# A change to a kernel

A Trainium2 kernel in raw Bass. Each change is traced through the code before it is run; then its result is given, and at the end why.

## The reference

~~~python
import numpy as np
import jax
import jax.numpy as jnp
def _softmax(x, axis=-1):
    return jax.nn.softmax(x, axis=axis)
def _gelu(x):
    return jax.nn.gelu(x, approximate=True)
def _silu(x):
    return jax.nn.silu(x)
def _sigmoid(x):
    return jax.nn.sigmoid(x)
def _layernorm(x, axis=-1, eps=1e-05):
    m = jnp.mean(x, axis=axis, keepdims=True)
    v = jnp.var(x, axis=axis, keepdims=True)
    return (x - m) / jnp.sqrt(v + eps)
def _scatter_add(tgt, idx, src, axis=0):
    return tgt.at[idx].add(src)
def _segment_sum(src, seg, n):
    return jax.ops.segment_sum(src, seg, n)
kernel_name = 'mk_recurrent_d1_jaxref_r8_88a42d'
def setup_inputs(seed: int=0):
    np.random.seed(seed)
    _w = jnp.asarray
    def _L0_attn_setup():
        import jax, jax.numpy as jnp
        import numpy as np
        B, S, M = (1, 256, 256)
        H, HKV, D = (32, 8, 64)
        SW = 128
        WAVELENGTH = 150000.0
        SCALE = D ** (-0.25)
        NEG = -1000000000.0
        def _cos_sin(seq_len, dtype):
            half = D // 2
            inv_freq = 1.0 / WAVELENGTH ** (jnp.arange(half, dtype=jnp.float32) * 2.0 / D)
            t = jnp.arange(seq_len, dtype=jnp.float32)
            freqs = t[:, None] * inv_freq[None, :]
            return (jnp.cos(freqs)[None, :, None, :].astype(dtype), jnp.sin(freqs)[None, :, None, :].astype(dtype))
        def _interleaved_rope(x, cos, sin):
            x_even = x[..., ::2]
            x_odd = x[..., 1::2]
            first = x_even * cos - x_odd * sin
            second = x_odd * cos + x_even * sin
            return jnp.stack([first, second], axis=-1).reshape(x.shape)
        key = jax.random.key(seed)
        ks = jax.random.split(key, 8)
        return {'hidden_states': jax.random.normal(ks[0], (B, S, M), jnp.float32), 'Wq': jax.random.normal(ks[1], (M, H, D), jnp.float32) * 0.02, 'bq': jnp.zeros((H, D), jnp.float32), 'Wk': jax.random.normal(ks[2], (M, HKV, D), jnp.float32) * 0.02, 'bk': jnp.zeros((HKV, D), jnp.float32), 'Wv': jax.random.normal(ks[3], (M, HKV, D), jnp.float32) * 0.02, 'bv': jnp.zeros((HKV, D), jnp.float32), 'Wo': jax.random.normal(ks[4], (H, D, M), jnp.float32) * 0.02, 'bo': jnp.zeros((M,), jnp.float32), 'sinks': jax.random.normal(ks[5], (H,), jnp.float32)}
    _L0_attn_in = _L0_attn_setup()
    def _L0_ffn_setup():
        import jax, jax.numpy as jnp
        import numpy as np
        FP8_MAX = 448.0
        SCALE_EPS = 1e-07
        key = jax.random.key(seed)
        k1, k2, k3 = jax.random.split(key, 3)
        in_f, out_f = (256, 256)
        x = jax.random.normal(k1, (4, 512, in_f), dtype=jnp.float32)
        w_fp32 = jax.random.normal(k2, (out_f, in_f), dtype=jnp.float32) * (1.0 / np.sqrt(in_f))
        weight = w_fp32.astype(jnp.float8_e4m3fn).astype(jnp.float32)
        weight_scale = jnp.ones((), dtype=jnp.float32)
        bound = 1.0 / np.sqrt(in_f)
        bias = jax.random.uniform(k3, (out_f,), dtype=jnp.float32, minval=-bound, maxval=bound)
        return {'x': x, 'weight': weight, 'weight_scale': weight_scale, 'bias': bias}
    _L0_ffn_in = _L0_ffn_setup()
    _d = {'L0_attn_hidden_states': _L0_attn_in['hidden_states'], 'L0_attn_Wq': _L0_attn_in['Wq'], 'L0_attn_bq': _L0_attn_in['bq'], 'L0_attn_Wk': _L0_attn_in['Wk'], 'L0_attn_bk': _L0_attn_in['bk'], 'L0_attn_Wv': _L0_attn_in['Wv'], 'L0_attn_bv': _L0_attn_in['bv'], 'L0_attn_Wo': _L0_attn_in['Wo'], 'L0_attn_bo': _L0_attn_in['bo'], 'L0_attn_sinks': _L0_attn_in['sinks'], 'L0_ffn_weight': _L0_ffn_in['weight'], 'L0_ffn_weight_scale': _L0_ffn_in['weight_scale'], 'L0_ffn_bias': _L0_ffn_in['bias']}
    _x0 = _d['L0_attn_hidden_states']
    _d['L0_attn_hidden_states'] = jax.random.normal(jax.random.fold_in(jax.random.key(seed), 1), (8, 512, 256), dtype=_x0.dtype)
    del _x0
    return _d
def reference(L0_attn_hidden_states, L0_attn_Wq, L0_attn_bq, L0_attn_Wk, L0_attn_bk, L0_attn_Wv, L0_attn_bv, L0_attn_Wo, L0_attn_bo, L0_attn_sinks, L0_ffn_weight, L0_ffn_weight_scale, L0_ffn_bias):
    def _L0_attn_ref(hidden_states, Wq, bq, Wk, bk, Wv, bv, Wo, bo, sinks):
        import jax, jax.numpy as jnp
        import numpy as np
        B, S, M = (1, 256, 256)
        H, HKV, D = (32, 8, 64)
        SW = 128
        WAVELENGTH = 150000.0
        SCALE = D ** (-0.25)
        NEG = -1000000000.0
        def _cos_sin(seq_len, dtype):
            half = D // 2
            inv_freq = 1.0 / WAVELENGTH ** (jnp.arange(half, dtype=jnp.float32) * 2.0 / D)
            t = jnp.arange(seq_len, dtype=jnp.float32)
            freqs = t[:, None] * inv_freq[None, :]
            return (jnp.cos(freqs)[None, :, None, :].astype(dtype), jnp.sin(freqs)[None, :, None, :].astype(dtype))
        def _interleaved_rope(x, cos, sin):
            x_even = x[..., ::2]
            x_odd = x[..., 1::2]
            first = x_even * cos - x_odd * sin
            second = x_odd * cos + x_even * sin
            return jnp.stack([first, second], axis=-1).reshape(x.shape)
        b, s, _ = hidden_states.shape
        groups = H // HKV
        q = jnp.einsum('bqm,muh->bquh', hidden_states, Wq) + bq
        k = jnp.einsum('bkm,mvh->bkvh', hidden_states, Wk) + bk
        v = jnp.einsum('bkm,mvh->bkvh', hidden_states, Wv) + bv
        cos, sin = _cos_sin(s, hidden_states.dtype)
        q = _interleaved_rope(q, cos, sin) * SCALE
        k = _interleaved_rope(k, cos, sin) * SCALE
        k = jnp.repeat(k, groups, axis=2)
        v = jnp.repeat(v, groups, axis=2)
        scores = jnp.einsum('bquh,bkuh->buqk', q, k)
        pos = jnp.arange(s)
        sw_mask = jnp.abs(pos[:, None] - pos[None, :]) <= SW
        scores = jnp.where(sw_mask[None, None, :, :], scores, NEG)
        sink_logits = jnp.broadcast_to(sinks[None, :, None, None], (b, H, s, 1))
        combined = jnp.concatenate([scores, sink_logits], axis=-1)
        probs = jax.nn.softmax(combined.astype(jnp.float32), axis=-1)
        attn = probs[..., :-1].astype(hidden_states.dtype)
        out = jnp.einsum('buqk,bkuh->bquh', attn, v)
        return jnp.einsum('bquh,uhm->bqm', out, Wo) + bo
    def _L0_ffn_ref(x, weight, weight_scale, bias):
        import jax, jax.numpy as jnp
        import numpy as np
        FP8_MAX = 448.0
        SCALE_EPS = 1e-07
        scale = jnp.maximum(jnp.max(jnp.abs(x)) / FP8_MAX, SCALE_EPS)
        x_q = (x / scale).astype(jnp.float8_e4m3fn).astype(jnp.float32)
        w = weight * weight_scale
        out = jnp.einsum('bsi,oi->bso', x_q, w) + bias
        return out
    x = L0_attn_hidden_states
    xn = _layernorm(x, axis=-1)
    s = _L0_attn_ref(xn, L0_attn_Wq, L0_attn_bq, L0_attn_Wk, L0_attn_bk, L0_attn_Wv, L0_attn_bv, L0_attn_Wo, L0_attn_bo, L0_attn_sinks)
    g = _silu(_L0_ffn_ref(xn, L0_ffn_weight, L0_ffn_weight_scale, L0_ffn_bias))
    x = x + s * g
    return x
_drawn_inputs = setup_inputs
def setup_inputs(seed=0):
    import zlib
    import numpy as np
    out = dict(_drawn_inputs(seed))
    spreads = {'L0_attn_bq': (0.0, 0.8),
     'L0_attn_bk': (0.0, 0.8),
     'L0_attn_bv': (0.0, 0.1),
     'L0_attn_bo': (0.0, 0.1)}
    factors = {'L0_attn_Wq': 2.981, 'L0_attn_Wk': 2.863, 'L0_attn_sinks': 8.0, 'L0_ffn_bias': 64.0}
    for name, (base, spread) in spreads.items():
        noise = np.random.default_rng([zlib.crc32(name.encode()), seed]).standard_normal(out[name].shape)
        drawn = base * np.exp(spread * noise) if base else spread * noise
        out[name] = jnp.asarray(drawn.astype(out[name].dtype))
    for name, factor in factors.items():
        out[name] = (out[name] * factor).astype(out[name].dtype)
    return out
~~~

## The kernel

This version passes the check below. Parts that the changes do not touch are left out, as marked.

~~~python
from contextlib import ExitStack
import numpy as np
import concourse.bass as bass
import concourse.mybir as mybir
F32 = mybir.dt.float32
F32R = mybir.dt.float32r
BF16 = mybir.dt.bfloat16
U32 = mybir.dt.uint32
ALU = mybir.AluOpType
ACT = mybir.ActivationFunctionType
AX = mybir.AxisListType
P = 128
BATCH, SEQ, M = 8, 512, 256
HEADS, KV, D = 32, 8, 64
GROUP = HEADS // KV
TILES = SEQ // P
KT = M // P
QW = GROUP * D
ROT = QW + D
PW = ROT + D
HW = 2 * D + 2
QKW = GROUP * HW + 3 * D
DV = D + 1
WINDOW = 128
WAVELENGTH = 150000.0
SCALE = D ** -0.25
LN_EPS = 1e-5
FP8_MAX, SCALE_EPS = 448.0, 1e-7
MASKED = -1e30
LOWEST = -3e38
EXPONENT_BITS = 0x7F800000
FP8_MIN_NORMAL = 2.0 ** -6
ROUND_TO_4_BITS = 1.5 * 2.0 ** 20
NP = 6
SIGMOID_LOWEST = -87.0
CHUNK = 1536
W_CHUNKS, O_CHUNKS = 2 * KT, 4
N_CHUNKS = W_CHUNKS + O_CHUNKS + 1
BLOCKS = [[k for k in (t - 1, t + 1, t) if 0 <= k < TILES] for t in range(TILES)]
FIRST = [sum(len(b) for b in BLOCKS[:t]) for t in range(TILES + 1)]
CUT = [sum(len(b) - 1 for b in BLOCKS[:t]) for t in range(TILES + 1)]
NB, NCUT = FIRST[-1], CUT[-1]
def at(eng, sem, per, step, k):
    if isinstance(step, int) and per * step + k <= 0:
        return
    eng.wait_ge(sem, step * per + k)
def stand_apart(eng, passed):
    eng.sem_inc(passed, 1)
def back(step, q, n):
    return (step, q - n) if q >= n else (step - 1, q - n + TILES)
def of_group(tensor, group, width):
    return tensor[:, group * width:(group + 1) * width] if isinstance(group, int) else \
        tensor[:, bass.ds(group * width, width)]
def filling(k, q):
    return (k + 2) * TILES + q if k is not None and k < 0 else None
def run_steps(eng, step, first):
# ... lines 57 to 59 left out
    with eng.Fori(0, BATCH) as n:
        for k in (0, 1):
            step(n * KV + k, k, (k + 2, k + 1, k, (k - 1) % KV), n, k)
        with eng.Fori(1, KV // 2 - 1) as pair:
            for k in (0, 1):
                g = pair * 2 + k
                step(n * KV + g, k, (g + 2, g + 1, g, g - 1), n, k + 2, pair - 1)
        for k in (KV - 2, KV - 1):
            step(n * KV + k, k % 2, ((k + 2) % KV, (k + 1) % KV, k, k - 1), n, k)
def gated_window_attention(nc, x, w_qkv, b_qkv, w_o, b_o, sinks, w_ffn, w_scale, b_ffn, rope_cos, rope_sin, out):
    x_t = x.rearrange("b (t p) m -> b p t m", p=P)
    out_t = out.rearrange("b (t p) m -> b p t m", p=P)
    with ExitStack() as ctx:
        def sb(name, shape, dt):
            return ctx.enter_context(nc.sbuf_tensor(name, shape, dt))
        w_hi = sb("w_hi", [P, KT, KV * PW], F32R)
        w_lo = sb("w_lo", [P, KT, KV * PW], F32R)
        wo_hi = sb("wo_hi", [P, KV * KT * M], F32R)
        wo_lo = sb("wo_lo", [P, KV * KT * M], F32R)
        ffn_hi = sb("ffn_hi", [P, KT * M], F32R)
        ffn_lo = sb("ffn_lo", [P, KT * M], F32R)
        bias = sb("bias", [P, KV * PW], F32)
        ffn_bias = sb("ffn_bias", [P, M], F32)
        bo_row = sb("bo_row", [1, 2 * M], F32)
        cos = sb("cos", [P, TILES, D], F32)
        sin = sb("sin", [P, TILES, D], F32)
        neg_sink = sb("neg_sink", [P, HEADS], F32)
        scale_w = sb("scale_w", [P, 1], F32)
        ident = sb("ident", [P, P], F32)
        ident_r = sb("ident_r", [P, P], F32R)
        ident_b = sb("ident_b", [P, P], BF16)
        ones = sb("ones", [1, P], F32)
        mask = sb("mask", [P, 3 * P], F32)
        eps = sb("eps", [P, TILES], F32)
        minus_half = sb("minus_half", [P, TILES], F32)
        x_in = sb("x_in", [P, TILES, M], F32)
# ... lines 96 to 102 left out
        ffn_e = sb("ffn_e", [P, 2, M], F32)
# ... lines 104 to 131 left out
        oT_hi = sb("oT_hi", [P, 2, KT * P], F32R)
        oT_lo = sb("oT_lo", [P, 2, KT * P], F32R)
        def bank(name):
            return ctx.enter_context(nc.psum_tensor(name, [P, 512], F32))
# ... lines 136 to 138 left out
        acc = [bank(f"acc{i}") for i in range(2)]
        pv = pv_bank[:, 0:GROUP * DV].rearrange("p (h d) -> p h d", h=GROUP)
        def sem(name):
            return ctx.enter_context(nc.semaphore(name))
# ... lines 143 to 169 left out
        s_ffn_z = sem("ffn_z")
        s_ffn_clamped = sem("ffn_clamped")
        s_ffn_exp = sem("ffn_exp")
        s_ffn_sum = sem("ffn_sum")
        s_ffn_inverse = sem("ffn_inverse")
        s_gate_done = sem("gate_done")
        s_xT_pe = sem("xT_pe")
        s_xT_hi_done = sem("xT_hi_done")
        s_xT_lo_done = sem("xT_lo_done")
        s_xqT_pe = sem("xqT_pe")
        s_xqT_done = sem("xqT_done")
        s_fin_read = sem("fin_read")
        s_fin_done = sem("fin_done")
        s_proj_pe = sem("proj_pe")
        s_proj_done = sem("proj_done")
        s_turn_self = sem("turn_self")
        s_turned_done = sem("turned_done")
        s_hi_done = sem("hi_done")
        s_lo_done = sem("lo_done")
        s_v_new_done = sem("v_new_done")
        s_v_ready = sem("v_ready")
        s_qfull_pe = sem("qfull_pe")
        s_qfull_done = sem("qfull_done")
        s_kT_pe = sem("kT_pe")
        s_kT_done = sem("kT_done")
# ... lines 195 to 207 left out
        s_norm_done = sem("norm_done")
        s_oT_pe = sem("oT_pe")
        s_oT_hi_done = sem("oT_hi_done")
        s_oT_lo_done = sem("oT_lo_done")
        s_wo_pe = sem("wo_pe")
        s_dve_passed = sem("dve_passed")
        s_pool_passed = sem("pool_passed")
        s_sp_passed = sem("sp_passed")
        stage_in = [ctx.enter_context(nc.semaphore(f"stage_in{j}")) for j in range(2)]
        block = ctx.enter_context(nc.Block())
        consts = [(scale_w[:, :], w_scale.partition_broadcast(P)), (neg_sink[:, :], sinks.partition_broadcast(P)),
                  (cos[:, :, :], rope_cos), (sin[:, :, :], rope_sin), (ffn_bias[:, :], b_ffn.partition_broadcast(P)),
                  (bo_row[0:1, 0:M], b_o.rearrange("(a m) -> a m", a=1)),
                  (bo_row[0:1, M:2 * M], b_o.rearrange("(a m) -> a m", a=1)),
                  (bias[:, :], b_qkv.partition_broadcast(P))]
        half = KV * PW // 2
        chunks = [(w_qkv[k, :, j * half:(j + 1) * half], w_hi[:, k, j * half:(j + 1) * half],
                   w_lo[:, k, j * half:(j + 1) * half]) for k in range(KT) for j in range(2)]
        chunks.append((w_ffn, ffn_hi[:, :], ffn_lo[:, :]))
        wide = KV * KT * M // O_CHUNKS
        chunks += [(w_o[:, j * wide:(j + 1) * wide], wo_hi[:, j * wide:(j + 1) * wide],
                    wo_lo[:, j * wide:(j + 1) * wide]) for j in range(O_CHUNKS)]
        FFN_CHUNK = W_CHUNKS
        def staged(n):
            width = chunks[n][1].shape[-1]
            return stage[:, (n % 2) * CHUNK:(n % 2) * CHUNK + width]
        @block.sync
        def _(sp):
            def load_x(n):
                if n >= 2:
                    sp.wait_ge(s_ln_done, n - 1)
                buf, got = (x_in, s_x_got) if n % 2 == 0 else (gate, s_x_odd_got)
                sp.dma_start(buf[:, :, :], x_t[n % BATCH]).then_inc(got, 16)
            def load_chunk(n):
                if n >= 2:
                    sp.wait_ge(s_w_lo_done, n - 1)
                sp.dma_start(staged(n), chunks[n][0]).then_inc(stage_in[n % 2], 16)
            load_x(0)
            load_chunk(0)
            load_chunk(1)
            for dst, src in consts:
                sp.dma_start(dst, src).then_inc(s_const_in, 16)
            load_x(1)
            for n in range(2, W_CHUNKS + 1):
                load_chunk(n)
            load_x(2)
            load_chunk(W_CHUNKS + 1)
            for n in range(3, BATCH + 1):
                load_x(n)
                if n + W_CHUNKS - 1 < N_CHUNKS:
                    load_chunk(n + W_CHUNKS - 1)
            sp.wait_ge(s_xq_done, 2)
            sp.dma_start(x_in[:, :, :], x_t[1]).then_inc(s_x_got, 16)
            def result(n, j, x_b, out_b):
                sp.dma_start(x_res[:, :, :], x_b[:, 2 * j:2 * j + 2, :]).then_inc(s_res_got, 16)
                sp.wait_ge(s_fin_done, n * 2 + (j + 1))
                if out_b is not None:
                    sp.dma_start(out_b[:, 2 * j:2 * j + 2, :], x_res[:, :, :]).then_inc(s_out_put, 16)
                    sp.wait_ge(s_out_put, n * 32 + (16 * j - 16))
                    if not isinstance(n, int):
                        stand_apart(sp, s_sp_passed)
            result(0, 0, x_t[0], None)
            result(0, 1, x_t[0], None)
            sp.wait_ge(s_xq_done, 4)
            sp.dma_start(x_in[:, :, :], x_t[2]).then_inc(s_x_got, 16)
            with sp.Fori(1, BATCH - 2) as n:
                for j in range(2):
                    result(n, j, x_t[bass.ds(n - 1, 1)][0], out_t[bass.ds(n - 1, 1)][0])
                sp.wait_ge(s_xq_done, n * 2 + 4)
                sp.dma_start(x_in[:, :, :], x_t[bass.ds(n + 2, 1)][0]).then_inc(s_x_got, 16)
            for n in range(BATCH - 2, BATCH + 1):
                for j in range(2):
                    result(n, j, x_t[n - 1], out_t[n - 1])
                if n == BATCH - 2:
                    sp.wait_ge(s_xq_done, 2 * BATCH)
                    sp.dma_start(x_in[:, :, :], x_t[0]).then_inc(s_x_got, 16)
            sp.wait_ge(s_x_got, 16 * (BATCH // 2 + BATCH + 1))
        @block.gpsimd
        def _(pool):
# ... lines 287 to 290 left out
            nc.gpsimd.memset(v[:, :, :, :], 1.0).then_inc(s_id_memset, 1)
            nc.gpsimd.memset(ones[:, :], 1.0).then_inc(s_ones_ready, 1)
            nc.gpsimd.memset(o_norm[:, :, :], 0.0).then_inc(s_norm_done, TILES - 1)
            nc.gpsimd.memset(sink_exp[:, :, :, :], 1.0).then_inc(s_sink_done, TILES)
            nc.gpsimd.memset(oT_hi[:, :, :].bitcast(F32), 0.0).then_inc(s_oT_hi_done, TILES - 2)
            nc.gpsimd.memset(oT_lo[:, :, :].bitcast(F32), 0.0).then_inc(s_oT_lo_done, TILES - 2)
            pool.sem_inc(s_cut_done, NCUT)
            pool.wait_ge(s_id_memset, 5)
            nc.gpsimd.affine_select(out=ident[:, :], in_=ident[:, :], compare_op=ALU.not_equal, fill=1.0, base=0,
                                    pattern=[[-1, P]], channel_multiplier=1).then_inc(s_id_ready, 1)
# ... lines 301 to 304 left out
            def rstd_of(n):
                pool.wait_ge(s_ln_stat, n + 1)
                nc.gpsimd.tensor_tensor(var_eps[:, :], moments[:, :, 1], eps[:, :], ALU.add).then_inc(s_ln_eps, 1)
                pool.wait_ge(s_ln_eps, n + 1)
                nc.gpsimd.tensor_tensor(rstd[:, :], var_eps[:, :], minus_half[:, :], ALU.pow).then_inc(s_ln_rstd, 1)
            def turn(a, q):
# ... lines 311 to 314 left out
                x_qk = proj[:, slot, 0:ROT]
                cos_q = cos[:, q, :].rearrange("p (a d) -> p a d", a=1).broadcast_to([P, GROUP + 1, D])
                sin_q = sin[:, q, :].rearrange("p (a i t) -> p a i t", a=1, t=2) \
                    .broadcast_to([P, GROUP + 1, D // 2, 2])
                nc.gpsimd.tensor_tensor(turned[:, slot, :].rearrange("p (h d) -> p h d", d=D),
                                        x_qk.rearrange("p (h d) -> p h d", d=D), cos_q, ALU.mult) \
                    .then_inc(s_turn_self, 1)
                nc.gpsimd.tensor_tensor(turn_s[:, :].rearrange("p (h i t) -> p h i t", i=D // 2, t=2),
                                        x_qk.rearrange("p (h i t) -> p h i t", i=D // 2, t=2)[:, :, :, ::-1],
                                        sin_q, ALU.mult).then_inc(s_turn_self, 1)
                at(pool, s_turn_self, 2 * TILES, a, 2 * q + 2)
                nc.gpsimd.tensor_tensor(turned[:, slot, :], turned[:, slot, :], turn_s[:, :], ALU.add) \
                    .then_inc(s_turned_done, 1)
            def split_lo(a, q, par):
                at(pool, s_hi_done, 2 * TILES, a, 2 * q + 2)
                parts = qk_parts[:, par, q, 0:(GROUP + 1) * HW].rearrange("p (h w) -> p h w", w=HW)
                nc.gpsimd.tensor_tensor(parts[:, :, 0:D], turned[:, q % 2, :].rearrange("p (h d) -> p h d", d=D),
                                        parts[:, :, D:2 * D].bitcast(F32), ALU.subtract).then_inc(s_lo_done, 1)
            def finish(n, j):
                pool.wait_ge(s_fin_read, n * 2 + (j + 1))
                pool.wait_ge(s_res_got, n * 32 + (16 * j + 16))
                nc.gpsimd.tensor_tensor(x_res[:, :, :], x_res[:, :, :], gate[:, 2 * j:2 * j + 2, :], ALU.add) \
                    .then_inc(s_fin_done, 1)
            def cut(c, q):
                for n, k in enumerate(BLOCKS[q]):
                    if k == q:
                        continue
                    at(pool, s_exp_done, NB, c + 1, FIRST[q] + n + 1)
                    sign = 1 if k > q else -1
                    pr = prob[:, q % 2 * 3 + n, :].rearrange("p (h n) -> p h n", h=GROUP)
                    stand_apart(pool, s_pool_passed)
                    nc.gpsimd.affine_select(out=pr, in_=pr, compare_op=ALU.is_ge, fill=0.0, base=0,
                                            pattern=[[0, GROUP], [sign, P]], channel_multiplier=-sign) \
# ... lines 348 to 368 left out
        def _(act):
# ... lines 370 to 380 left out
            def x_high(n, k):
                act.wait_ge(s_xT_pe, n * KT + (k + 1))
                nc.scalar.activation(xT_hi[:, k, :], ring[2 - k][:, :], ACT.Copy).then_inc(s_xT_hi_done, 1)
            def xq_turned(n, k):
                act.wait_ge(s_xqT_pe, n * KT + (k + 1))
                nc.scalar.activation(xqT[:, k, :], ring[2][:, :], ACT.Copy).then_inc(s_xqT_done, 1)
            def scale_x(n):
                act.wait_ge(s_xn_done, n + (BATCH + 1))
                nc.scalar.activation(x_in[:, :, :], xn[:, :, :], ACT.Copy, scale=inv_scale[:, 0:1]) \
                    .then_inc(s_x_scaled, 1)
            def ffn_exp(b, j):
                act.wait_ge(s_ffn_clamped, b * 2 + j + 1)
                nc.scalar.activation(ffn_e[:, :, :], ffn_e[:, :, :], ACT.Exp, scale=-1.0) \
                    .then_inc(s_ffn_exp, 1)
            def exps(c, q, n):
                at(act, s_score_pe, NB, c, FIRST[q] + n + 1)
                nc.scalar.activation(prob[:, q % 2 * 3 + n, :], score[(FIRST[q] + n) % 2][:, :], ACT.Exp) \
                    .then_inc(s_exp_done, 1)
            def q_full(b, q):
                at(act, s_qfull_pe, TILES, b, q + 1)
                nc.scalar.activation(qT_full[:, q, :], ring[0][:, :], ACT.Copy).then_inc(s_qfull_done, 1)
# ... lines 402 to 407 left out
            def q_high(b, q, par):
                at(act, s_qhigh_pe, TILES, b, q + 1)
                nc.scalar.activation(qT_high[0:D + 2, q, :], ring[2][0:D + 2, :], ACT.Copy).then_inc(s_qhigh_done, 1)
                nc.scalar.activation(sink_exp[:, par, q, :], sink_arg[:, q, :], ACT.Exp).then_inc(s_sink_done, 1)
# ... lines 412 to 418 left out
            def v_aside(a, q):
                at(act, s_v_ready, 1, a, 0)
                nc.scalar.activation(v_new[:, q, :], proj[:, q % 2, ROT:PW], ACT.Copy).then_inc(s_v_new_done, 1)
            def keep_v(b, par):
                at(act, s_v_new_done, TILES, b, TILES)
                at(act, s_pv_pe, TILES, b - 1, TILES)
                nc.scalar.activation(v[:, par, :, 0:D], v_new[:, :, :], ACT.Copy).then_inc(s_v_ready, 1)
            def o_high(c, q):
                at(act, s_oT_pe, TILES, c + 1, q + 1)
                nc.scalar.activation(oT_hi[:, q % 2, :], ring[2][:, 0:KT * P], ACT.Copy).then_inc(s_oT_hi_done, 1)
            def step(it, par, groups, n=None, k=None, half=None):
                _, b, c, _ = groups
# ... lines 431 to 475 left out
            def first():
                act.wait_ge(s_inv_ready, 1)
                scale_x(0)
                for k in range(KT):
                    xq_turned(0, k)
# ... lines 481 to 484 left out
        def _(dve):
            def statistics(n, buf, tiles):
                for t in tiles:
                    nc.vector.bn_stats(stats[:, t, :], buf[:, t, :]).then_inc(s_ln_bn, 1)
            def moments_of(n):
                at(dve, s_xn_done, 1, n, 0)
                for t in range(TILES):
                    at(dve, s_ln_bn, TILES, n, t + 1)
                    stand_apart(dve, s_dve_passed)
                    last = nc.vector.bn_aggr(moments[:, t, :], stats[:, t, :])
                last.then_inc(s_ln_stat, 1)
            def normalise(n, buf, tiles):
                at(dve, s_ln_rstd, 1, n, 1)
                at(dve, s_xqT_pe, KT, n - (BATCH + 1), KT)
                for t in tiles:
                    last = nc.vector.tensor_scalar(xn[:, t, :], buf[:, t, :], moments[:, t, 0:1], rstd[:, t:t + 1],
                                                   ALU.subtract, ALU.mult)
                if TILES - 1 in tiles:
                    last.then_inc(s_xn_done, 1)
            nc.vector.memset(kT_low[D:D + 32, :, :].bitcast(F32), 1.0).then_inc(s_ones_ready, 1)
            def measure(n):
                dve.wait_ge(s_xn_done, n + 1)
                nc.vector.tensor_reduce(absmax[:, n:n + 1], xn[:, :, :], AX.XY, ALU.max,
                                        apply_absolute_value=True).then_inc(s_ln_done, 1)
            def chunk_low(n):
                dve.wait_ge(s_w_hi_done, n + 1)
                _, hi, lo = chunks[n]
                nc.vector.tensor_tensor(lo, staged(n), hi.bitcast(F32), ALU.subtract).then_inc(s_w_lo_done, 1)
# ... lines 513 to 522 left out
            def quantise(n, j):
                val, big = x_in[:, 2 * j:2 * j + 2, :], ffn_e[:, :, :]
                at(dve, s_quant_self, 6, n, 3 * j + 2)
                nc.vector.tensor_tensor(val, val, big, ALU.add).then_inc(s_quant_self, 1)
                at(dve, s_quant_self, 6, n, 3 * j + 3)
                nc.vector.tensor_tensor(xq[:, 2 * j:2 * j + 2, :], val, big, ALU.subtract).then_inc(s_xq_done, 1)
            def x_low(n, k):
                at(dve, s_xT_hi_done, KT, n, k + 1)
                nc.vector.tensor_tensor(xT_lo[:, k, :], ring[2 - k][:, :], xT_hi[:, k, :].bitcast(F32),
                                        ALU.subtract).then_inc(s_xT_lo_done, 1)
            def ffn_bias_on(b, j):
                dve.wait_ge(s_fin_done, b * 2 + (j + 1))
                dve.wait_ge(s_ffn_pe, b * 2 + (j + 1))
                nc.vector.tensor_tensor(gate[:, 2 * j:2 * j + 2, :],
                                        ring[2][:, :].rearrange("p (t m) -> p t m", t=2),
                                        ffn_bias[:, :].rearrange("p (a m) -> p a m", a=1)
                                        .broadcast_to([P, 2, M]), ALU.add).then_inc(s_ffn_z, 1)
            def ffn_clamp(b, j):
                dve.wait_ge(s_ffn_z, b * 2 + 2)
                dve.wait_ge(s_xq_done, b * 2 + 2)
                dve.wait_ge(s_gate_done, b * 2 + j + 2)
                nc.vector.tensor_scalar(ffn_e[:, :, :], gate[:, bass.ds(j * 2, 2), :], SIGMOID_LOWEST, None,
                                        ALU.max).then_inc(s_ffn_clamped, 1)
            def ffn_one_more(b, j):
                dve.wait_ge(s_ffn_exp, b * 2 + j + 1)
                nc.vector.tensor_scalar(ffn_e[:, :, :], ffn_e[:, :, :], 1.0, None, ALU.add).then_inc(s_ffn_sum, 1)
            def ffn_invert(b, j, part):
                if part == 0:
                    dve.wait_ge(s_ffn_sum, b * 2 + j + 1)
                e = ffn_e[:, part // 2, part % 2 * P:(part % 2 + 1) * P]
                nc.vector.reciprocal(e, e).then_inc(s_ffn_inverse, 1)
            def ffn_gate(b, j):
                dve.wait_ge(s_ffn_inverse, b * 8 + j * 4 + 4)
                pair = gate[:, bass.ds(j * 2, 2), :]
                nc.vector.tensor_tensor(pair, pair, ffn_e[:, :, :], ALU.mult).then_inc(s_gate_done, 1)
            def gated(n, j):
                if j == 0:
                    dve.wait_ge(s_gate_done, n * 2 + 2)
                dve.wait_ge(s_wo_pe, n * (TILES * KV) + (2 + 2 * j))
                pair = gate[:, 2 * j:2 * j + 2, :]
                nc.vector.tensor_tensor(pair, acc[j][:, :].rearrange("p (t m) -> p t m", t=2), pair, ALU.mult) \
                    .then_inc(s_fin_read, 1)
            def projected(a, g, q):
                at(dve, s_proj_pe, TILES, a, q + 1)
                at(dve, s_turned_done, TILES, a, q - 1)
                at(dve, s_v_new_done, TILES, a, q - 1)
                nc.vector.tensor_tensor(proj[:, q % 2, :], ring[1][:, 0:PW], of_group(bias, g, PW), ALU.add) \
                    .then_inc(s_proj_done, 1)
            def maximum(b, q, h):
                if h == 0:
                    at(dve, s_neg_done, TILES, b, q)
                at(dve, s_max_pe, TILES * GROUP, b, GROUP * q + h + 1)
                k0 = max(q - 1, 0)
                cols = (min(q + 1, TILES - 1) - k0 + 1) * P
                m0 = (k0 - q + 1) * P
                stand_apart(dve, s_dve_passed)
                nc.vector.tensor_tensor_reduce(junk[:, h % 2, 0:cols], ring[h % 2][:, 0:cols], mask[:, m0:m0 + cols],
                                               1.0, LOWEST, ALU.add, ALU.max, row_max[:, h:h + 1]) \
                    .then_inc(s_max_done, 1)
            def negated(b, g, q, par):
                at(dve, s_max_done, TILES * GROUP, b, GROUP * (q + 1))
                at(dve, s_sink_done, TILES, b, q + 1)
                n_s = of_group(neg_sink, g, GROUP)
                nc.vector.tensor_scalar(neg_max[:, :], row_max[:, :], -1.0, None, ALU.mult).then_inc(s_small_self, 1)
                at(dve, s_small_self, 2 * TILES, b, 2 * q + 1)
                nc.vector.tensor_tensor(neg_max[:, :], neg_max[:, :], n_s, ALU.min).then_inc(s_small_self, 1)
                at(dve, s_small_self, 2 * TILES, b, 2 * q + 2)
                parts = qk_parts[:, par, q, 0:GROUP * HW].rearrange("p (h w) -> p h w", w=HW)
                nc.vector.tensor_copy(parts[:, :, 2 * D], neg_max[:, :]).then_inc(s_mh_done, 1)
                nc.vector.tensor_tensor(sink_arg[:, q, :], neg_max[:, :], n_s, ALU.subtract)
                at(dve, s_mh_done, TILES, b, q + 1)
                nc.vector.tensor_tensor(parts[:, :, 2 * D + 1], neg_max[:, :], parts[:, :, 2 * D].bitcast(F32),
                                        ALU.subtract).then_inc(s_neg_done, 1)
            def normalised(c, q, par):
# ... lines 597 to 603 left out
                nc.vector.tensor_tensor(o_norm[:, :, :], pv[:, :, 0:D],
                                        rden[:, :].rearrange("p (h a) -> p h a", a=1).broadcast_to([P, GROUP, D]),
                                        ALU.mult).then_inc(s_norm_done, 1)
            def o_low(c, q):
                at(dve, s_oT_hi_done, TILES, c + 1, q + 1)
                nc.vector.tensor_tensor(oT_lo[:, q % 2, :], ring[2][:, 0:KT * P], oT_hi[:, q % 2, :].bitcast(F32),
                                        ALU.subtract).then_inc(s_oT_lo_done, 1)
            def largest():
                dve.wait_ge(s_ln_done, BATCH)
                nc.vector.tensor_reduce(amax[:, :], absmax[:, :], AX.X, ALU.max).then_inc(s_amax_done, 1)
                dve.wait_ge(s_amax_pe, 1)
                nc.vector.tensor_reduce(scale_row[:, 0:1], ring[0][0:1, 0:P], AX.X, ALU.max).then_inc(s_amax_self, 1)
                dve.wait_ge(s_amax_self, 1)
                nc.vector.tensor_scalar(scale_row[:, 1:2], scale_row[:, 0:1], 1.0 / FP8_MAX, SCALE_EPS, ALU.mult,
                                        ALU.max).then_inc(s_amax_self, 1)
                dve.wait_ge(s_amax_self, 2)
                nc.vector.reciprocal(scale_row[:, 2:3], scale_row[:, 1:2]).then_inc(s_amax_self, 1)
                dve.wait_ge(s_scale_pe, 1)
                nc.vector.tensor_copy(inv_scale[:, :], ring[1][:, 0:1]).then_inc(s_inv_ready, 1)
            def beside(n, k, q, half):
                fill = filling(k, q)
                if fill is not None:
                    m = fill + 2
                    if m <= BATCH:
                        buf, got = (x_in, s_x_got) if m % 2 == 0 else (gate, s_x_odd_got)
                        dve.wait_ge(got, 16 * (m // 2 + 1))
                        statistics(m, buf, range(TILES))
                        moments_of(m)
                        if m > 2:
                            measure(m - 1)
                    else:
                        largest()
                elif (k, q) == (0, 0):
                    dve.wait_ge(s_x_got, n * 16 + 16 * (BATCH // 2 + 2))
                    statistics(n + (BATCH + 1), x_in, (0, 1))
                elif (k, q) == (0, 1):
                    gated(n, 0)
                    statistics(n + (BATCH + 1), x_in, (2, 3))
                elif (k, q) == (0, 2):
                    moments_of(n + (BATCH + 1))
                elif (k, q) == (0, 3):
                    gated(n, 1)
                    normalise(n + (BATCH + 1), x_in, (0, 1))
                elif (k, q) == (1, 0):
                    normalise(n + (BATCH + 1), x_in, (2, 3))
                elif (k, q) == (1, 2):
                    ffn_bias_on(n, 0)
                elif (k, q) == (1, 3):
                    ffn_bias_on(n, 1)
                elif (k, q) == (KV - 2, 0):
                    x_low(n + 1, 0)
                    x_low(n + 1, 1)
                elif (k, q) == (2, 0):
                    ffn_clamp(n, half)
                elif (k, q) == (2, 2):
                    ffn_one_more(n, half)
                elif k in (2, 3) and 3 <= (k - 2) * TILES + q <= 6:
                    ffn_invert(n, half, (k - 2) * TILES + q - 3)
                elif (k, q) == (3, 3):
                    ffn_gate(n, half)
                elif (k, q) in ((KV - 2, 2), (KV - 1, 0)):
                    exponents(n + 1, k - (KV - 2))
                elif (k, q) in ((KV - 2, 3), (KV - 1, 1)):
                    quantise(n + 1, k - (KV - 2))
            def step(it, par, groups, n=None, k=None, half=None):
                a, b, c, _ = groups
                for q in range(TILES):
                    b_group = b if q >= 1 else c
                    beside(n, k, q, half)
                    projected(it + 2, a, q)
                    b_step, b_tile = back(it + 1, q, 1)
                    if b_group is not None:
                        for h in range(GROUP):
                            maximum(b_step, b_tile, h)
                    if c is not None:
                        o_low(*back(it, q, 2))
                    if b_group is not None:
                        negated(b_step, b_group, b_tile, 1 - par if q >= 1 else par)
                    if c is not None:
                        normalised(*back(it, q, 1), par if q >= 1 else 1 - par)
                    fill = filling(k, q)
                    if fill is not None and fill + 2 <= BATCH:
                        dve.wait_ge(s_ln_done, fill + 2)
                        normalise(fill + 2, x_in if fill % 2 == 0 else gate, range(TILES))
                    if fill is not None and W_CHUNKS + fill < N_CHUNKS:
                        chunk_low(W_CHUNKS + fill)
            dve.sem_inc(s_norm_self, 2 * (TILES - 1))
# ... lines 691 to 707 left out
            dve.wait_ge(s_const_in, 16 * len(consts))
            nc.vector.tensor_scalar(neg_sink[:, :], neg_sink[:, :], -1.0, None, ALU.mult).then_inc(s_sink_negated, 1)
            dve.wait_ge(s_sink_negated, 1)
            def first():
                for j in range(2):
                    exponents(0, j)
                    quantise(0, j)
            run_steps(dve, step, first)
            o_low(*back(BATCH * KV, 0, 2))
            normalised(BATCH * KV - 1, TILES - 1, (BATCH * KV - 1) % 2)
            gated(BATCH, 0)
            o_low(*back(BATCH * KV, 1, 2))
            gated(BATCH, 1)
        @block.tensor
        def _(pe):
            def start_acc(n, j):
                if n is not None:
                    pe.wait_ge(s_fin_read, n * 2 + (j + 1))
                nc.tensor.matmul(acc[j][:, :], ones[:, :], bo_row[:, :], start=True, stop=True,
                                 skip_group_check=True)
            def ring2_read(it, q):
                at(pe, s_oT_lo_done, TILES, it + 1, q - 2)
            def turn_x(n, k):
                for t in range(TILES):
                    last = nc.tensor.transpose(ring[2 - k][:, t * P:(t + 1) * P], xn[:, t, k * P:(k + 1) * P],
                                               ident[:, :])
                last.then_inc(s_xT_pe, 1)
            def turn_xq(n, k):
                for t in range(TILES):
                    last = nc.tensor.matmul(ring[2][:, t * P:(t + 1) * P], xq[:, t, k * P:(k + 1) * P],
                                            ident_b[:, :], start=True, stop=True)
                last.then_inc(s_xqT_pe, 1)
            def ffn(b, j):
                pe.wait_ge(s_xqT_done, b * KT + KT)
                for t in range(2):
                    tile = 2 * j + t
                    for k in range(KT):
                        for part in (ffn_hi, ffn_lo):
                            last = nc.tensor.matmul(ring[2][:, t * M:(t + 1) * M], xqT[:, k, tile * P:(tile + 1) * P],
                                                    part[:, k * M:(k + 1) * M], start=(k == 0 and part is ffn_hi),
                                                    stop=(k == KT - 1 and part is ffn_lo))
                last.then_inc(s_ffn_pe, 1)
# ... lines 750 to 781 left out
            def score_rows(b, q, h, par, it, now):
# ... lines 783 to 792 left out
                nc.tensor.matmul(ring[h % 2][:, 0:cols], qT_full[:, q, h * P:(h + 1) * P],
                                 kT_high[:, par, k0 * P:k0 * P + cols], start=True, stop=True).then_inc(s_max_pe, 1)
            def scores(c, q, n, par):
                k, blk = BLOCKS[q][n], FIRST[q] + n
# ... lines 797 to 803 left out
                nc.tensor.matmul(score[blk % 2][:, :], kT_low[0:D + 2, par, k * P:(k + 1) * P],
                                 qT_high[0:D + 2, q, :], start=False, stop=True).then_inc(s_score_pe, 1)
            def weigh(c, q, h, par):
                if h == 0:
# ... lines 808 to 812 left out
                for n, k in enumerate(BLOCKS[q]):
                    last = nc.tensor.matmul(pv[:, h, :], prob[:, q % 2 * 3 + n, h * P:(h + 1) * P],
                                            v[:, par, k, :], start=(n == 0), stop=(n == len(BLOCKS[q]) - 1))
                if h == GROUP - 1:
                    last.then_inc(s_pv_pe, 1)
            def turn_o(c, q):
                at(pe, s_norm_done, TILES, c + 1, q + 1)
                o_flat = o_norm[:, :, :].rearrange("p h d -> p (h d)")
                for k in range(KT):
                    last = nc.tensor.transpose(ring[2][:, k * P:(k + 1) * P], o_flat[:, k * P:(k + 1) * P],
                                               ident[:, :])
                last.then_inc(s_oT_pe, 1)
            def out_project(c, g, q):
                at(pe, s_oT_lo_done, TILES, c + 1, q + 1)
                for k in range(KT):
                    for left, right in ((oT_hi, wo_hi), (oT_hi, wo_lo), (oT_lo, wo_hi)):
                        w_g = right[:, (g * KT + k) * M:(g * KT + k + 1) * M] if isinstance(g, int) else \
                            right[:, bass.ds(g * (KT * M) + k * M, M)]
                        last = nc.tensor.matmul(acc[q // 2][:, (q % 2) * M:(q % 2 + 1) * M],
                                                left[:, q % 2, k * P:(k + 1) * P], w_g, start=False, stop=True,
                                                skip_group_check=True)
                last.then_inc(s_wo_pe, 1)
            def largest():
                pe.wait_ge(s_amax_done, 1)
                pe.wait_ge(s_max_done, TILES * GROUP - 2 * GROUP)
                nc.tensor.transpose(ring[0][0:1, 0:P], amax[:, :], ident[:, :]).then_inc(s_amax_pe, 1)
                pe.wait_ge(s_amax_self, 3)
                nc.tensor.matmul(ring[1][:, 0:1], ones[:, :], scale_row[:, 2:3], start=True, stop=True) \
                    .then_inc(s_scale_pe, 1)
            def beside(n, k, q):
                if filling(k, q) == BATCH - 1:
                    largest()
                elif (k, q) == (0, 3):
                    start_acc(n, 0)
                elif (k, q) == (1, 0):
                    start_acc(n, 1)
                elif k == 1 and q >= 2:
                    ring2_read(n * KV + k, q)
                    ffn(n, q - 2)
                elif (k, q) == (KV - 2, 0):
                    pe.wait_ge(s_xn_done, n + (BATCH + 2))
                    ring2_read(n * KV + k, q)
                    turn_x(n + 1, 0)
                    at(pe, s_max_done, TILES * GROUP, n * KV + k, TILES * GROUP - GROUP)
                    turn_x(n + 1, 1)
                elif k == KV - 1 and q >= 2:
                    pe.wait_ge(s_xq_done, n * 2 + 4)
                    ring2_read(n * KV + k, q)
                    turn_xq(n + 1, q - 2)
            def step(it, par, groups, n=None, k=None, half=None):
                a, b, c, before = groups
                with_c = c is not None
                for q in range(TILES):
                    with_b1 = (b if q >= 1 else c) is not None
                    with_b2 = (b if q >= 2 else c) is not None
                    b1, b1_par = back(it + 1, q, 1), 1 - par if q >= 1 else par
                    b2, b2_par = back(it + 1, q, 2), 1 - par if q >= 2 else par
# ... lines 870 to 899 left out
                    def high_half():
# ... lines 901 to 906 left out
                        elif q == 1:
                            at(pe, s_kT_done, 2, it + 1, 2)
                        else:
                            ring2_read(it, q)
                            if not with_c or q == 0:
# ... lines 912 to 914 left out
                    def row(h):
                        if with_b1:
                            score_rows(*b1, h, b1_par, it, q)
                    def weighed(h):
                        if with_c:
                            weigh(*c1, h, c1_par)
                    def heads_turn():
                        if with_c:
                            at(pe, s_qhigh_done, TILES, it + 1, q - 1)
                            turn_o(*back(it, q, 2))
                    def outwards():
                        if with_c:
                            c3, c3_tile = back(it, q, 3)
                            out_project(c3, c if q == 3 else before, c3_tile)
                    if new_x:
                        row(0)
                        weighed(0)
                        weighed(1)
                        projection()
                        high_half()
                        weighed(2)
                        weighed(3)
                        row(1)
                        heads_turn()
                        row(2)
                        outwards()
                        row(3)
                    elif q == 0:
                        high_half()
                        row(0)
# ... lines 945 to 953 left out
                    elif q == 1:
# ... lines 955 to 964 left out
                        outwards()
                    else:
                        high_half()
                        row(0)
# ... lines 969 to 971 left out
                        heads_turn()
                        row(2)
                        weighed(2)
                        row(3)
                        weighed(3)
                        outwards()
            pe.wait_ge(s_id_ready, 5)
            pe.wait_ge(s_ones_ready, 2)
            pe.wait_ge(s_xn_done, 1)
            turn_x(0, 0)
            turn_x(0, 1)
            pe.wait_ge(s_const_in, 16 * len(consts))
            start_acc(None, 0)
            start_acc(None, 1)
            pe.wait_ge(s_xT_lo_done, KT)
            pe.wait_ge(s_w_lo_done, W_CHUNKS)
            pe.sem_inc(s_pv_pe, TILES - 1)
            pe.sem_inc(s_oT_pe, TILES - 2)
            pe.sem_inc(s_wo_pe, TILES - 3)
            def first():
                pe.wait_ge(s_xq_done, 2)
                pe.wait_ge(s_qhigh_done, 2)
                turn_xq(0, 0)
                pe.wait_ge(s_xqT_done, 1)
                turn_xq(0, 1)
                pe.wait_ge(s_xqT_done, KT)
                pe.wait_ge(s_w_lo_done, N_CHUNKS)
            run_steps(pe, step, first)
            END = BATCH * KV
# ... lines 1001 to 1009 left out
def kernel(L0_attn_hidden_states, L0_attn_Wq, L0_attn_bq, L0_attn_Wk, L0_attn_bk, L0_attn_Wv, L0_attn_bv, L0_attn_Wo,
# ... lines 1011 to 1013 left out
    def host(a):
        return np.asarray(a)
# ... lines 1016 to 1032 left out
    args = [nc.dram_tensor(n, a.shape, mybir.dt.from_np(a.dtype), kind="ExternalInput").ap()
            for n, a in arrays.items()]
    out = nc.dram_tensor("out", (BATCH, SEQ, M), F32, kind="ExternalOutput").ap()
# ... lines 1036 to 1039 left out
~~~

## The check

Each version is built for the chip and then run in the instruction-level simulator with its race detector on. The run must end, and the outputs must be finite and agree with the reference within bounds. A version can fail by a data race, a semaphore race, a deadlock, NaN or inf, wrong values, a read of memory that it has not written, or a refusal by the build. The simulator fills memory that was never written with NaN and refuses most reads of bytes that still belong to an earlier tile.

## Change 1, to the kernel above

~~~diff
--- before.py
+++ after.py
@@ -80,7 +80,7 @@
         ffn_lo = sb("ffn_lo", [P, KT * M], F32R)
         bias = sb("bias", [P, KV * PW], F32)
         ffn_bias = sb("ffn_bias", [P, M], F32)
-        bo_row = sb("bo_row", [1, 2 * M], F32)
+        out_bias = sb("out_bias", [P, M], F32)
         cos = sb("cos", [P, TILES, D], F32)
         sin = sb("sin", [P, TILES, D], F32)
         neg_sink = sb("neg_sink", [P, HEADS], F32)
@@ -179,6 +179,7 @@
         s_xqT_pe = sem("xqT_pe")
         s_xqT_done = sem("xqT_done")
         s_fin_read = sem("fin_read")
+        s_gated = sem("gated")
         s_fin_done = sem("fin_done")
         s_proj_pe = sem("proj_pe")
         s_proj_done = sem("proj_done")
@@ -217,8 +218,7 @@
         block = ctx.enter_context(nc.Block())
         consts = [(scale_w[:, :], w_scale.partition_broadcast(P)), (neg_sink[:, :], sinks.partition_broadcast(P)),
                   (cos[:, :, :], rope_cos), (sin[:, :, :], rope_sin), (ffn_bias[:, :], b_ffn.partition_broadcast(P)),
-                  (bo_row[0:1, 0:M], b_o.rearrange("(a m) -> a m", a=1)),
-                  (bo_row[0:1, M:2 * M], b_o.rearrange("(a m) -> a m", a=1)),
+                  (out_bias[:, :], b_o.partition_broadcast(P)),
                   (bias[:, :], b_qkv.partition_broadcast(P))]
         half = KV * PW // 2
         chunks = [(w_qkv[k, :, j * half:(j + 1) * half], w_hi[:, k, j * half:(j + 1) * half],
@@ -331,7 +331,7 @@
                 nc.gpsimd.tensor_tensor(parts[:, :, 0:D], turned[:, q % 2, :].rearrange("p (h d) -> p h d", d=D),
                                         parts[:, :, D:2 * D].bitcast(F32), ALU.subtract).then_inc(s_lo_done, 1)
             def finish(n, j):
-                pool.wait_ge(s_fin_read, n * 2 + (j + 1))
+                pool.wait_ge(s_gated, n * 2 + (j + 1))
                 pool.wait_ge(s_res_got, n * 32 + (16 * j + 16))
                 nc.gpsimd.tensor_tensor(x_res[:, :, :], x_res[:, :, :], gate[:, 2 * j:2 * j + 2, :], ALU.add) \
                     .then_inc(s_fin_done, 1)
@@ -560,8 +560,12 @@
                     dve.wait_ge(s_gate_done, n * 2 + 2)
                 dve.wait_ge(s_wo_pe, n * (TILES * KV) + (2 + 2 * j))
                 pair = gate[:, 2 * j:2 * j + 2, :]
-                nc.vector.tensor_tensor(pair, acc[j][:, :].rearrange("p (t m) -> p t m", t=2), pair, ALU.mult) \
-                    .then_inc(s_fin_read, 1)
+                sums = ffn_e[:, :, :]
+                nc.vector.tensor_tensor(sums, acc[j][:, :].rearrange("p (t m) -> p t m", t=2),
+                                        out_bias[:, :].rearrange("p (a m) -> p a m", a=1).broadcast_to([P, 2, M]),
+                                        ALU.add).then_inc(s_fin_read, 1)
+                dve.wait_ge(s_fin_read, n * 2 + j + 1)
+                nc.vector.tensor_tensor(pair, sums, pair, ALU.mult).then_inc(s_gated, 1)
             def projected(a, g, q):
                 at(dve, s_proj_pe, TILES, a, q + 1)
                 at(dve, s_turned_done, TILES, a, q - 1)
@@ -638,13 +642,14 @@
                     statistics(n + (BATCH + 1), x_in, (0, 1))
                 elif (k, q) == (0, 1):
                     gated(n, 0)
+                elif (k, q) == (0, 2):
                     statistics(n + (BATCH + 1), x_in, (2, 3))
-                elif (k, q) == (0, 2):
                     moments_of(n + (BATCH + 1))
                 elif (k, q) == (0, 3):
                     gated(n, 1)
+                elif (k, q) == (1, 0):
                     normalise(n + (BATCH + 1), x_in, (0, 1))
-                elif (k, q) == (1, 0):
+                elif (k, q) == (1, 1):
                     normalise(n + (BATCH + 1), x_in, (2, 3))
                 elif (k, q) == (1, 2):
                     ffn_bias_on(n, 0)
@@ -672,10 +677,12 @@
                     beside(n, k, q, half)
                     projected(it + 2, a, q)
                     b_step, b_tile = back(it + 1, q, 1)
-                    if b_group is not None:
-                        for h in range(GROUP):
+                    for h in range(GROUP):
+                        if c is not None and h == GROUP - 1 and q != 1:
+                            o_low(*back(it, q, 2))
+                        if b_group is not None:
                             maximum(b_step, b_tile, h)
-                    if c is not None:
+                    if c is not None and q == 1:
                         o_low(*back(it, q, 2))
                     if b_group is not None:
                         negated(b_step, b_group, b_tile, 1 - par if q >= 1 else par)
@@ -720,11 +727,6 @@
             gated(BATCH, 1)
         @block.tensor
         def _(pe):
-            def start_acc(n, j):
-                if n is not None:
-                    pe.wait_ge(s_fin_read, n * 2 + (j + 1))
-                nc.tensor.matmul(acc[j][:, :], ones[:, :], bo_row[:, :], start=True, stop=True,
-                                 skip_group_check=True)
             def ring2_read(it, q):
                 at(pe, s_oT_lo_done, TILES, it + 1, q - 2)
             def turn_x(n, k):
@@ -822,14 +824,15 @@
                     last = nc.tensor.transpose(ring[2][:, k * P:(k + 1) * P], o_flat[:, k * P:(k + 1) * P],
                                                ident[:, :])
                 last.then_inc(s_oT_pe, 1)
-            def out_project(c, g, q):
+            def out_project(c, g, q, fresh=False):
                 at(pe, s_oT_lo_done, TILES, c + 1, q + 1)
                 for k in range(KT):
                     for left, right in ((oT_hi, wo_hi), (oT_hi, wo_lo), (oT_lo, wo_hi)):
                         w_g = right[:, (g * KT + k) * M:(g * KT + k + 1) * M] if isinstance(g, int) else \
                             right[:, bass.ds(g * (KT * M) + k * M, M)]
                         last = nc.tensor.matmul(acc[q // 2][:, (q % 2) * M:(q % 2 + 1) * M],
-                                                left[:, q % 2, k * P:(k + 1) * P], w_g, start=False, stop=True,
+                                                left[:, q % 2, k * P:(k + 1) * P], w_g,
+                                                start=fresh and k == 0 and left is oT_hi and right is wo_hi, stop=True,
                                                 skip_group_check=True)
                 last.then_inc(s_wo_pe, 1)
             def largest():
@@ -842,10 +845,6 @@
             def beside(n, k, q):
                 if filling(k, q) == BATCH - 1:
                     largest()
-                elif (k, q) == (0, 3):
-                    start_acc(n, 0)
-                elif (k, q) == (1, 0):
-                    start_acc(n, 1)
                 elif k == 1 and q >= 2:
                     ring2_read(n * KV + k, q)
                     ffn(n, q - 2)
@@ -925,7 +924,10 @@
                     def outwards():
                         if with_c:
                             c3, c3_tile = back(it, q, 3)
-                            out_project(c3, c if q == 3 else before, c3_tile)
+                            fresh = (k, q) in ((0, 3), (1, 1))
+                            if (k, q) in ((0, 3), (1, 1)):
+                                pe.wait_ge(s_fin_read, n * 2 + 1 + k)
+                            out_project(c3, c if q == 3 else before, c3_tile, fresh)
                     if new_x:
                         row(0)
                         weighed(0)
@@ -981,8 +983,9 @@
             turn_x(0, 0)
             turn_x(0, 1)
             pe.wait_ge(s_const_in, 16 * len(consts))
-            start_acc(None, 0)
-            start_acc(None, 1)
+            for j in range(2):
+                nc.tensor.matmul(acc[j][:, :], ones[:, :], bias[0:1, 0:2 * M], start=True, stop=True,
+                                 skip_group_check=True)
             pe.wait_ge(s_xT_lo_done, KT)
             pe.wait_ge(s_w_lo_done, W_CHUNKS)
             pe.sem_inc(s_pv_pe, TILES - 1)
~~~

### Trace

1. The hunks, in order.
- `bo_row` [1, 512] becomes `out_bias` [128, 256] fp32, 1 KiB per partition against 2 KiB.
- New semaphore `s_gated`.
- `consts`: two `bo_row` loads become one broadcast load; `len(consts)` goes from 8 to 7.
- `finish` waits on `s_gated` in place of `s_fin_read`.
- `gated`: `acc[j] + out_bias` goes into `ffn_e` (increments `s_fin_read`), a self-wait follows, then `pair = sums * pair` (increments `s_gated`).
- DVE `beside`: `statistics` of tiles 2, 3 moves to (0,2); `normalise` moves to (1,0) and (1,1).
- DVE `step`: `o_low` moves ahead of `maximum` h=3, except at q=1.
- `start_acc` is removed, with its `s_fin_read` wait.
- `out_project` gets `fresh`, which sets `start` on its first matmul.
- PE `beside` loses both `start_acc` calls.
- `outwards`: fresh at (0,3) and (1,1), behind `s_fin_read >= 2n+1+k`.
- Prologue: `acc[j]` is seeded from `ones` and `bias[0:1, 0:512]`.

2. Operands. `out_bias` is written by a `consts` DMA. DVE and PE wait `16 * len(consts)`, now 112; any other engine's wait on `s_const_in` is left out. The add has one PSUM input and a broadcast SBUF input, all fp32, and both views are [128, 2, 256]. `bias` is fp32 and KV*PW = 3072 wide, so 0:512 lies inside it. The prologue matmul has K=1, M=128, N=512, one bank, and follows the constants wait. Its value reaches only `gated(0, j)`, whose result is dropped by `result(0, j, x_t[0], None)`.

3. Does `fresh` land on the first matmul into each bank? `back(it, q, 3)` gives (it, 0) for q=3 and (it-1, q+1) for q=0..2. For batch n:
- (0,3): group 0, tile 0, `acc[0]` columns 0:256, fresh.
- (1,0): group 0, tile 1, `acc[0]` columns 256:512, no start.
- (1,1): group 0, tile 2, `acc[1]` columns 0:256, fresh.
- (1,2): group 0, tile 3, `acc[1]` columns 256:512, no start.
The last writes of group 7 are tile 1 at (0,0) and tile 3 at (0,2) of the next batch, both before the next fresh matmul on their banks. The Trainium skill, "PSUM — Partial Sum Buffer", states that `first_mm` clears the bits of the whole bank and that a later matmul overwrites where the bit is clear. Tiles 1 and 3 therefore overwrite, and no open group loses its bits. Inside the `Fori`, k is passed as 2 or 3, never 0 or 1. In the filling steps `c` can be `None`, which skips the body of `outwards`.

4. PE against the DVE read of `acc`. At (0,3) the wait is 2n+1, met by the add in `gated(n, 0)`. At (1,1) it is 2n+2, met by the add in `gated(n, 1)`. For n=7 these are 15 and 16. The write at (1,0) follows the wait at (0,3) on the same queue. Cycle test: `gated(n, 0)` waits `s_wo_pe >= 32n+2`. The count starts at 1 and gains one per q, so (0,0) gives 32n+2 and (0,2) gives 32n+4, the value `gated(n, 1)` needs. Both come before the PE waits, and both PE waits sit later than the removed ones. No cycle forms.

5. `s_fin_read` and `s_gated`. Each gains 1 per `gated`, 18 in all. DVE self-waits on `s_fin_read` after each add, so the increments are separated. The `s_gated` increments are separated by that same self-wait of the following call. Pool's 2n+j+1 on `s_gated` is the count it previously used, and it marks the write of `pair`.

6. The new use of `ffn_e`, against earlier users. `gated(n, 0)` runs at (0,1). The last `ffn_gate` read of `ffn_e` is covered by `s_gate_done >= 2n+2`. `ffn_clamp` waits `2b+j+2`, which for b=0, j=0 is 2, so two counts are preset. The two gates of batch n-1 bring the total to 2n+2, which matches. Among the other users are `exponents` (left out) and, last, `quantise(n, 1)`, for n above 0 at (7,1) of the previous batch. The last instruction of `quantise` reads `big` = `ffn_e` and increments `s_xq_done` to 2n+2. `gated` has no wait on it. Is there an indirect one?
- DVE waits `s_x_got >= 16n + 96` at (0,0). Prologue loads into `x_in` are n = 0, 2, 4, 6, 8, giving 80. The load of `x_t[1]` after `sp.wait_ge(s_xq_done, 2)` gives 96, the value for n=0.
- For n=1 the value is 112, the load after `s_xq_done >= 4`.
- In the loop, the load after `s_xq_done >= 2n+4` serves batch n+1.
The chain quantise → SP → DMA → DVE (0,0) precedes `gated(n, 0)`, so this pair is ordered. For n=8 the wait `s_wo_pe` passes through PE, which waited `s_xq_done >= 18` at (7,2).

7. `ffn_e` between the two calls. `gated(n, 0)` ends with `tensor_tensor(pair, sums, pair, ALU.mult).then_inc(s_gated, 1)`, a read of `ffn_e`. `gated(n, 1)` begins by overwriting all of `ffn_e`. Its only wait is `s_wo_pe >= 32n+4`. Only Pool waits on `s_gated`, so a direct edge is absent. The Trainium skill, "VectorE: DVE Perf Modes", warns that the drain between DVE ops is not a visibility fence, so the indirect edges need testing.
- In the loop, (0,1) to (0,3): after the multiply, `negated` waits on `s_small_self` for later DVE instructions, and `projected`, `maximum` and `normalised` feed PE. The Trainium skill, "PSUM — Partial Sum Buffer", gives VectorE a strict FIFO queue. A wait on a later DVE instruction's completion increment therefore stands between the read and the write.
- In the tail: `gated(BATCH, 0)`, `o_low(*back(64, 1, 2))`, `gated(BATCH, 1)`. `o_low(63, 3)` waits `s_oT_hi_done >= 260` and increments `s_oT_lo_done` to 260. `gated(8, 1)` waits `s_wo_pe >= 260`. The count at (0,0) of a batch 8 would be 258 for tile 1, so 260 is tile 3 of step 63. `out_project(63, g, 3)` waits `at(pe, s_oT_lo_done, TILES, 64, 4)` = 260, the increment of that `o_low`, issued after the multiply. The PE tail itself is left out. The chain multiply → `o_low` → PE → `gated(8, 1)` closes the pair.

8. `ffn_e` against later users. `ffn_clamp(n, 0)` at (2,0) writes it after `s_ffn_z >= 2n+2`, from `ffn_bias_on(n, 1)`. That call waited `s_fin_done >= 2n+2`, and Pool's `finish(n, 1)` waited `s_gated >= 2n+2`. This is a full semaphore chain.

9. Moved `normalise`. `s_xn_done` now rises at DVE (1,1), one slot later. ACT's `scale_x` and PE's (6,0) wait on the count; their slots in ACT's `step` are left out. `normalise` waits `s_ln_rstd` from Pool's `rstd_of`, which follows `moments_of` at (0,2), unchanged. `moments_of` waits `s_ln_bn` per tile, so putting `statistics` directly before it is covered. ACT's wait for batch n at DVE (1,1) precedes `exponents` at (6,2) with wide slack.

10. Moved `o_low`. It now waits `s_oT_hi_done` before `maximum` h=3. PE order for `new_x` and q≥2 is `row(1)`, `heads_turn()`, `row(2)`. `turn_o` needs `s_norm_done` from an earlier q and `s_qhigh_done` from an earlier tile, not `maximum` h=3. `maximum` h=2 needs `row(2)`, which does not wait on `o_low`. The orders at q=0 and q=1 are partly left out; q=1 keeps its old place. The `o_low` counts and their order are unchanged, and `ring[2]` is a separate bank from `ring[h % 2]`.

11. Weighing. The arithmetic is (sum + b_o) × gate, as before. No certain fault is found. The riskiest new access is the overwrite of `ffn_e` in `gated(n, 1)`. It is closed only indirectly, in the tail by `at(pe, s_oT_lo_done, TILES, c + 1, q + 1)` together with `dve.wait_ge(s_wo_pe, ...)`. A race report on that pair is the possible failure, with a deadlock at q=0 behind it. The forecast is a pass.

Verdict before the run: it passes the check (chance of passing: 66 in 100).

### Result

The version passed the check.

## Why change 1 passed

A near version gave wrong values:

~~~text
output 0 (8, 512, 256): relative error 1.383e-01 (under 2e-2 is asked for); farthest at (0, 41, 41): -149.65272521972656 for -247.67800903320312
~~~

From that version to this one:

~~~diff
--- before.py
+++ after.py
@@ -925,5 +925,5 @@
                         if with_c:
                             c3, c3_tile = back(it, q, 3)
-                            fresh = (k, q) in ((0, 3), (1, 0), (1, 1), (1, 2))
+                            fresh = (k, q) in ((0, 3), (1, 1))
                             if (k, q) in ((0, 3), (1, 1)):
                                 pe.wait_ge(s_fin_read, n * 2 + 1 + k)
~~~

With `start_acc` gone, each batch's sum in `acc[j]` must be opened by a projection matmul, and two tiles share each bank: `acc[q // 2][:, (q % 2) * M:(q % 2 + 1) * M]`. The deciding rule is in the Trainium skill, "PSUM — Partial Sum Buffer": `first_mm` clears the written-bits of the whole 2 KiB bank, not the data, and a later matmul without it overwrites where the bit is clear.

`fresh = (k, q) in ((0, 3), (1, 1))` starts only tiles 0 and 2 of group 0. Tiles 1 and 3 find clear bits, overwrite, then accumulate.

The near version also starts at (1,0) and (1,2), tiles 1 and 3. The start at (1,0) clears the bits that tile 0 set at (0,3), so group 1's first matmul into tile 0, at (1,3), overwrites group 0's sum. Tile 2 loses it likewise. One group of eight is missing from half the rows, which fits a finite relative error of 1.383e-01. The farthest point, row 41, lies in tile 0 (rows 0 to 127). The message names no instruction, but the two versions differ in this line alone, so the extra starts at (1,0) and (1,2) made the wrong values.

The pass settles nothing about the chip. The add in `gated(n, 1)` overwrites `ffn_e` with no wait on `s_gated`; behaviour on hardware is not run.

The trace in hindsight. Step 3 decided it: one start per bank, at (0,3) and (1,1), with tiles 1 and 3 overwriting on clear bits.

No step's conclusion is found false. Step 3's sentence "Inside the `Fori`, k is passed as 2 or 3" holds only for the inner loop over `pair`; the outer loop over `n` also passes 0, 1, 6 and 7, and the fresh starts run there.

Step 6's preset of two on `s_gate_done` is inferred from `ffn_clamp`, not printed. Step 7's PE tail, step 9's ACT slots and step 10's PE orders at q=0 and q=1, with its `row(1)` at q≥2, rested on left-out lines. In the loop, step 7 rested on VectorE queue order plus waits on later instructions, not on a wait on `s_gated`.

The result settles, for the simulator, both doubts of step 11: no race report on the `ffn_e` overwrite and no deadlock from the moved `o_low`.

To carry over. When a seeding matmul is removed and `start=True` moves onto the real matmuls, list the accumulation groups that are open at once in the same PSUM bank and quadrant and check that only the first matmul issued among them starts, since a second start clears the written-bits of a neighbour that is still accumulating.
